# Causal attention layer with score-ranked token selection, GELU feed-forward and normalisation

A Trainium2 kernel in raw Bass, and a series of changes to it. Each change is traced through the code, then its result is given.

The kernel builds a `Table` that assigns projection jobs, attention score pieces, score tiles and value products to numbered beats, and each of the five engines walks the same beats from `T.first` to `T.last` with its own share of the work. `sync` loads and stores tensors by DMA, `scalar` and `vector` split operands into a high and a low part and evacuate PSUM banks, `gpsimd` sets up constants and gathers rows, and `tensor` issues matmuls and transposes into banks of `PS`. Tokens are then ranked by score, listed through an indirect DMA, gathered, and passed through a feed-forward block with two weight matrices. Order across engines comes from counted semaphores alone; within an engine the program order of the beat loop decides which wait is met first.

## The inputs

The reference program's inputs, by name, type and shape:

~~~text
L0_attn_encodings: float32 [8, 1024, 512]
L0_attn_W_attn: float32 [512, 1536]
L0_attn_b_attn: float32 [1536]
L0_attn_W_out: float32 [512, 512]
L0_attn_b_out: float32 [512]
L0_ffn_w_router: float32 [512]
L0_ffn_W1: float32 [512, 2048]
L0_ffn_b1: float32 [2048]
L0_ffn_W2: float32 [2048, 512]
L0_ffn_b2: float32 [512]
~~~

## The kernel

This version passes the check below. Parts that the changes do not touch are left out, as marked.

~~~python
from contextlib import ExitStack
import concourse.bass as bass
from concourse import mybir
F32 = mybir.dt.float32
F32R = mybir.dt.float32r
BF16 = mybir.dt.bfloat16
U32 = mybir.dt.uint32
ALU = mybir.AluOpType
ACT = mybir.ActivationFunctionType
AX = mybir.AxisListType.X
P = 128
B = 8
N = 1024
D = 512
F = 2048
H = 16
HD = 32
HG = 4
KT = D // P
FT = F // P
TT = N // P
SCALE = float(HD) ** -0.5
NEG = -1.0e30
BIG = 3.0e38
EPS = 1e-5
U = 8 * B
BEATS = 16
A_AT = ((0.0, 8.5), (8.5, 30.0))
B_AT = ((28.0, 36.5), (36.5, 58.0))
F_LAG = (1.6, 1.6)
A_BANKS = (0, 1, 2)
B_BANKS = (3, 4)
PV_BANK = 5
D_BANKS = (6, 7)
UP_BANKS = (0, 1)
DOWN_BANK = 2
LAG = 2
FF_PE, FF_ACT, FF_DVE, FF_EVERY = 64 * 16 + 28, 64 * 16 + 31, 64 * 16 + 32, 4
def unit(u):
    return u // 8, u // 2 % 4, u % 2
def ksteps(u):
    return 4 * (u % 2 + 1)
def ksteps_before(u):
    return 12 * (u // 2) + 4 * (u % 2)
def tiles_before(u):
    return 4 * ksteps_before(u)
def chunks(u):
    c = u % 2
    some = [((h_,), qt, 0, 512, 0) for qt in range(4) for h_ in range(4)] if c else []
    last = [((0, 1, 2, 3), 0), ((0, 1), 1), ((2, 3), 1)] + [((h_,), qt) for qt in (2, 3) for h_ in range(4)]
    return some + [(hh, qt, 512 * c, P * (qt + 1), c) for hh, qt in last]
def added(u, k):
    return 10 * (u // 2) + 3 * (u % 2) + k - 1 if 1 <= k < ksteps(u) else None
def added_before(u):
    return 10 * (u // 2) + 3 * (u % 2)
def diag(u, k):
    i = k - 4 * (u % 2)
    return 4 * u + i if i >= 0 else None
def width(u, k):
    return 512 - max(0, k - 4 * (u % 2)) * P
# ... lines 61 to 85 left out
PIECES = {"K": [1] * 12, "Q": [1] * 12, "V": [1] * 12, "O": [1] * 13, "T": [2], "S": [1], "N": [4], "C": [4] * 4}
TICKS = 54
FIRST_SLOT, LAST_SLOT = -2, U + 5
def earliest(job):
    if job[0] == "N":
        return 14 if job[1] % 2 else 10
    if job[0] == "O" and job[1] == B - 1:
        return (8, 0, 4, 8, 12, 0, 4, 8)[job[2]]
    if job[0] == "T":
        return 2 * job[1]
    if job[0] == "S":
        return 7 if job[1] == B - 1 else 0
    return 0
class Table:
    def __init__(self):
# ... lines 101 to 103 left out
        for slot in range(FIRST_SLOT, LAST_SLOT):
# ... lines 105 to 112 left out
            for m in range(BEATS):
# ... lines 114 to 117 left out
                for j, k in self.pieces[n]:
                    if k == 0:
                        self.start[j] = n
                    self.beat[j] = n
        self.streams()
        self.nat, self.packs, self.freed = {}, {}, {}
        for job in self.order:
            if job[0] in "KQ":
                self.nat[job] = len(self.nat)
                n = self.beat[job] + 2
                if job[0] == "K" and job[1] >= 1:
                    i, c = job[1:]
                    last = (2 * i - 3, 7) if c else (2 * i - 3, 3)
# ... lines 131 to 133 left out
        v = a = 0
        for n in range(self.first, self.last):
            for job in self.vector_in(n):
                v += 1
# ... lines 138 to 143 left out
        for job in self.order:
            if job[0] in "KQV":
                self.x_users[self.x_half(job)] = max(self.number[job], self.x_users.get(self.x_half(job), 0))
        self.o_jobs = [j for j in self.order if j[0] == "O"]
        self.o_beat, self.o_conv, self.o_load, self.t_load = {}, {}, {}, {}
        taken = self.first
        for o, j in enumerate(self.o_jobs):
            self.o_beat.setdefault(self.beat[j], []).append(j)
            ready = self.beat["N", 8 * j[1] + 6 + j[2] // 4] + 5
            conv = self.start[j] - 3
            load = self.start[j] - 9
            fetch = max(self.start[j] - 9, ready, taken + 1)
            conv = max(conv, fetch + 2)
            if o >= 1:
                conv = max(conv, self.beat[self.o_jobs[o - 1]])
            if o >= 2:
                load = max(load, self.beat[self.o_jobs[o - 2]] + 6)
            assert conv < self.start[j], (j, self.start[j], conv, fetch, ready, taken)
            taken = conv
            self.o_conv.setdefault(conv, []).append(j)
            self.o_load.setdefault(load, []).append(j)
            self.t_load.setdefault(fetch, []).append(j)
    def streams(self):
        self.tiles, self.formed, self.products = {}, {}, {}
        ring = []
        for u in range(U):
            at, end = A_AT[u % 2]
            some = chunks(u)
            work = [1.3 if len(x[0]) == 4 else 0.8 if x[3] == 384 else 1.0 for x in some]
            for j, x in enumerate(some):
                p = u // 2 * 2 * BEATS + at + (end - at) * sum(work[:j]) / sum(work)
                ring.append((p, ("A", u, j, x)))
            ring.append((u // 2 * 2 * BEATS + end + F_LAG[u % 2], ("F", u)))
            at, end = B_AT[u % 2] if u else (28.0, 36.5)
            work = [168 + 0.87 * width(u, t // 4) for t in range(4 * ksteps(u))]
            for t in range(4 * ksteps(u)):
                p = u // 2 * 2 * BEATS + at + (end - at) * sum(work[:t]) / sum(work)
                self.tiles.setdefault(int(p), []).append((p, (u, t // 4, t % 4)))
                self.formed[u, t // 4] = int(p)
            last = ksteps(u) - 1
            for k in range(ksteps(u)):
                n = self.formed[u, max(k, last) if k == last - 1 else k] + (2 if diag(u, k) is None else 3)
                self.products.setdefault(n, []).append((u, k))
        self.scored = {}
        for b in range(B):
            self.scored[b] = self.beat["O", b, TT - 1] + 9 if b < B - 2 else self.beat["S", b]
            if b < B - 2:
                ring.append((self.scored[b] + 0.9, ("S", b)))
        self.ring, self.ring_no = {}, {}
# ... lines 193 to 195 left out
    def vector_in(self, n):
        now = self.ended.get(n, [])
        return [j for j in self.ended.get(n - 1, []) if j[0] in "KQT"] + [
            j for j in self.ended.get(n - 2, []) if j[0] == "N"] + [j for j in now if j[0] in "OCS"]
    def x_half(self, job):
        if job[0] == "K":
            return job[1] // 4, job[2]
        if job[0] == "Q":
            return job[1] // 8, job[1] % 2
        return job[1] // 2, job[2] // 2
    def ring_in(self, n):
        return [(j, x) for p, j, x in self.ring.get(n, ())]
    def score_tiles(self, n):
        return [x for p, x in self.tiles.get(n, ())]
    def steps_formed(self, n):
        return [x[:2] for x in self.score_tiles(n) if x[2] == 3]
    def pv_steps(self, n):
        return self.products.get(n, [])
def count_ranks(e, s, cs, score, srow, cmpb, t):
    rk = cs["rk"]
    col = score[:, t:t + 1]
    a, b = t * P, t * P + P
    e.tensor_scalar(cmpb[:, a:N], srow[:, a:N], col, None, ALU.is_gt, ALU.add,
                    accum_out=rk[:, 1, t:t + 1]).then_inc(s["v_rank"], 1)
    e.wait_ge(s["v_rank"], cs["rank_n"] + 1)
    if t:
        e.tensor_scalar(cmpb[:, 0:a], srow[:, 0:a], col, None, ALU.is_ge, ALU.add, accum_out=rk[:, 0, t:t + 1])
    e.scalar_tensor_tensor(out=cmpb[:, a:b], in0=srow[:, a:b], scalar=col, in1=cs["ltri"][:], op0=ALU.is_equal,
                           op1=ALU.mult, accum_out=rk[:, 2, t:t + 1]).then_inc(s["v_rank"], 1)
    e.wait_ge(s["v_rank"], cs["rank_n"] + 2)
    cs["rank_n"] += 2
def list_ranks(e, s, cs, b):
    if b >= 2:
        e.wait_ge(s["lst", b % 2], 16 * TT * (b // 2))
    p, rk, rku, lst, sg = b % 2, cs["rk"], cs["rku"], cs["lst"], cs["sg"]
    e.tensor_tensor(rk[:, 1, :], rk[:, 0, :], rk[:, 1, :], ALU.add).then_inc(s["v_rank"], 1)
    e.wait_ge(s["v_rank"], cs["rank_n"] + 1)
    e.tensor_tensor(rk[:, 1, :], rk[:, 1, :], rk[:, 2, :], ALU.add).then_inc(s["v_rank"], 1)
    e.wait_ge(s["v_rank"], cs["rank_n"] + 2)
    cs["rank_n"] += 2
# ... lines 236 to 240 left out
def store_ranks(e, s, cs, b, t, lD):
    p = b % 2
    if t == 0:
        e.wait_ge(s["rank_list"], b + 1)
    e.indirect_dma_start(lD[:, :], bass.IndirectOffsetOnAxis(ap=cs["rku"][:, p, t:t + 1], axis=0),
                         cs["lst"][:, p, t, :], None).then_inc(s["lst", p], 16)
def ff_steps(first, n):
    i, rest = divmod(n - first, FF_EVERY)
    return [i] if n >= first and rest == 0 else []
def ff_later(first, last):
    done = -(-(last - first) // FF_EVERY)
    assert 11 <= done < FT
    return [(b, i) for b in range(B) for i in range(FT + LAG) if b or i >= done]
def layer(nc, s, args, dr, cs, out):
    T = Table()
    x, xt, wqkv, wo, bat, b_out, w_router, W1, b1, W2, b2 = args
    with ExitStack() as st:
        def sb(name, shape, dt):
            return st.enter_context(nc.sbuf_tensor(name, shape, dt))
        with ExitStack() as ff:
            def over(name, shape, dt):
                return ff.enter_context(nc.sbuf_tensor(name, shape, dt))
            def weight(name):
                return over(name, [P, F], F32R)
# ... lines 265 to 278 left out
            G = over("G", [P, 2, 512], F32)
        with ExitStack() as ff:
            def place(name, size):
                ff.enter_context(nc.sbuf_tensor(name, [P, size], F32))
            def raw(name):
                return ff.enter_context(nc.sbuf_tensor(name, [P, F], F32))
            place("r0", 4 * 1024)
            Wo_raw = raw("Wo_raw")
            Wk_raw = ff.enter_context(nc.sbuf_tensor("Wk_raw", [P, 1024], F32))
            Wv_raw = ff.enter_context(nc.sbuf_tensor("Wv_raw", [P, 1024], F32))
            x_raw = ff.enter_context(nc.sbuf_tensor("x_raw", [P, KT, N], F32))
# ... lines 290 to 298 left out
            srow0 = ff.enter_context(nc.sbuf_tensor("srow0", [P, N], F32))
            cmpb0 = ff.enter_context(nc.sbuf_tensor("cmpb0", [P, N], BF16))
        with ExitStack() as ff:
            ff.enter_context(nc.sbuf_tensor("r6", [P, 6 * 1024], F32))
            W1r0, W1r1, W1r2 = [ff.enter_context(nc.sbuf_tensor(f"W1r{k}", [P, F], F32)) for k in range(3)]
# ... lines 304 to 312 left out
        CB = sb("CB", [P, D], F32R)
        Qp = sb("Qp", [98, 4, 4, 512], F32R)
        Kp = sb("Kp", [98, 4, 4, 512], F32R)
        V = sb("V", [P, 6, 2, 256], F32)
# ... lines 317 to 346 left out
        PS = st.enter_context(nc.psum_tensor("PS", [P, 8, 512], F32))
        PO = PS[:, PV_BANK, :]
        bA, sc, sg = cs["battn"], cs["sc"], cs["sg"]
        hD, scD, wD, oD = dr["h"], dr["sc"], dr["wqkv"], dr["o"]
        xr = x.rearrange("b (t p) d -> b t p d", p=P)
        outr = out.rearrange("b (t p) d -> b t p d", p=P)
        outf = out.rearrange("b n d -> (b n) d")
        lD = dr["list"].rearrange("(b r t p) a -> b r p t a", b=B, r=2, p=P)
        def bank(job):
            return PS[:, D_BANKS[T.number[job] % 2], :]
        def done(job):
            return s["d_mm"], T.number[job] + 1
        def freed(job):
            name, value = T.freed[job]
            return s[name], value
        def packed(job):
            return s["nat", T.nat[job] % 3], 48 * (T.nat[job] // 3 + 1)
        def steps_done(u):
            return s["pv"], ksteps_before(u + 1)
        def tiles_read(u, k):
            return s["b_mm"], tiles_before(u) + 4 * k
        def formed(u, k):
            return s["b_exp"], tiles_before(u) + 4 * k + 4
        last_x = max(T.x_users[B - 1, c] for c in range(2))
        last_o = T.number["O", B - 1, TT - 1]
        def x_high(b, c, k):
            return (s["x_hi"], 2 * (2 * b + c - 1) + k // 2 + 1) if b or c else (s["x0_hi"], k + 1)
        def summed(u):
            return done(("N", u))
        def o_number(job):
            return job[1] * TT + job[2]
        def probs(u, k):
            if k == 0:
                return acc[:, u % 2, :, :]
            a = added(u, k) % 3
            return Pm[:, a, :, :] if a < 2 else P3[:, :, :]
        Wkf = [w.rearrange("p j k n -> p (j k n)") for w in Wk]
        Wvf = [w.rearrange("p k n -> p (k n)") for w in Wv]
        load_w = {T.beat["K", i - 1, 1] + 1: i for i in range(1, 4 * B)}
        load_v = {T.beat["V", q - 1, 3] + 1: q for q in range(1, 2 * B)}
        load_x = {BEATS * 8 * b - (21 if c else 30): (b, c) for b in range(1, B) for c in range(2)}
        load_x[-15] = (0, 1)
        w_first, v_first, wo_at = T.beat["K", 0, 0] + 4, -13, 14
        o_beat, o_conv, o_load, t_load = T.o_beat, T.o_conv, T.o_load, T.t_load
        o_store = {}
        for u in range(U):
            o_store.setdefault(T.beat["N", u] + 3, []).append(u)
        sc_beat = {T.scored[b]: b for b in range(B)}
        rank_at = BEATS * (U - 1) - 2
        rank_beat = {rank_at + 2 * t: t for t in range(TT + 1)}
        list_beat = {rank_at + 2 * TT + 1 + t: t for t in range(TT)}
        list_load, gather_beat = rank_at + 3 * TT + 2, rank_at + 3 * TT + 4
        w1_load = {BEATS * (U - 1) - 2: (0, 1, 2), BEATS * (U - 1) + 11: (3,)}
        w1_hi = {BEATS * (U - 1) + 14 + 2 * k: divmod(k, 2) for k in range(8)}
        w1_lo = {BEATS * (U - 1) + 16 + 2 * k: divmod(k, 2) for k in range(8)}
        w2_step = {0: 4, 2: 5, 5: 6, 10: 7}
        copied = {}
        for n in range(T.first, T.last):
            for u, k in T.pv_steps(n):
                if k == ksteps(u) - 1:
                    copied[n] = u
        def sync(e):
            def ff_load(c):
                if c < 4:
                    e.dma_start(ff_raw[c][:, :], W1[c * P:c * P + P, :]).then_inc(s["rw", c], 16)
                else:
                    e.dma_start(ff_raw[c][:, :].rearrange("p (k n) -> p k n", k=4), W2[c - 4]).then_inc(s["rw", c], 16)
            def load_scores(b):
                e.wait_ge(s["rank_list"], b)
                e.wait_ge(s["scd"], 16 * (b + 1))
                e.dma_start(srow7[:, :], scD[b].rearrange("(a n) -> a n", a=1).broadcast_to([P, N])
                            ).then_inc(s["srow7"], 16)
            def load_list(b):
                e.wait_ge(s["lst", b % 2], 16 * TT * (b // 2 + 1))
                if b >= 2:
                    for t in range(4):
                        e.wait_ge(s["fo", t], 16 * (b - 1))
                e.dma_start(li[:, b % 2, :, :], lD[b, 0]).then_inc(s["li", b % 2], 16)
            def x_half(b, c):
                if b:
                    e.wait_ge(s["d_mm"], T.x_users[b - 1, c] + 1)
                e.dma_start(x_raw[:, :, c * 512:c * 512 + 512], xt[b, c]).then_inc(s["xraw", c], 16)
            def w_raw(i):
                if i == 0:
                    e.dma_start(Wk_raw[:, 512:1024], wqkv[0, :, 512:1024]).then_inc(s["w_in"], 16)
                else:
                    e.dma_start(Wk_raw[:, :], wqkv[i]).then_inc(s["w_in"], 16)
            def v_raw(q):
                e.dma_start(Wv_raw[:, :], wqkv[4 + q]).then_inc(s["v_in"], 16)
            def store(item, parts, sem):
                for k in range(2):
                    e.dma_start(wD[item, :, 1024 * k:1024 * k + 1024], parts[k].bitcast(F32)).then_inc(sem, 16)
            def load(item, parts, sem):
                for k in range(2):
                    e.dma_start(parts[k].bitcast(F32), wD[item, :, 1024 * k:1024 * k + 1024]).then_inc(sem, 16)
            e.dma_start(Wk_raw[:, 0:512], wqkv[0, :, 0:512]).then_inc(s["wq_in"], 16)
            for k in range(KT):
                e.dma_start(x_raw[:, k, 0:512], xt[0, 0, :, k, :]).then_inc(s["x0", k], 16)
            w_raw(0)
            e.dma_start(cs["battn"][:], bat).then_inc(s["bias"], 16)
            v_raw(0)
            x_half(0, 1)
            for n in range(T.first, T.last):
                if n == w_first:
                    e.wait_ge(s["w_split"], 2)
                    store(0, Wkf, s["w_st"])
                if n == wo_at:
                    e.dma_start(Wo_raw[:, :], wo).then_inc(s["wo_in"], 16)
                    e.dma_start(wrB[:], w_router.rearrange("(a n) -> a n", a=1).broadcast_to([P, D])
                                ).then_inc(s["rows"], 16)
                    e.dma_start(crow, b_out.rearrange("(a n) -> a n", a=1)).then_inc(s["rows"], 16)
                if n == wo_at + 19:
                    e.wait_ge(s["v_split"], 1)
                    store(4, Wvf, s["v_st"])
                if n in load_x and load_x[n][0] > 0:
                    x_half(*load_x[n])
                if n in load_w:
                    i = load_w[n]
                    e.wait_ge(*done(("K", i - 1, 1)))
                    e.wait_ge(s["w_st"], 32 * min(i, 4))
                    if i < 4:
                        w_raw(i)
                    else:
                        load(i % 4, Wkf, s["w_in"])
                if n in load_v:
                    q = load_v[n]
                    e.wait_ge(*done(("V", q - 1, 3)))
                    e.wait_ge(s["v_st"], 32 * min(q, 2))
                    if q < 2:
                        v_raw(q)
                    else:
                        load(4 + q % 2, Wvf, s["v_in"])
                if n - 7 in load_w and load_w[n - 7] < 4:
                    i = load_w[n - 7]
                    e.wait_ge(s["w_split"], 2 * i + 2)
                    store(i, Wkf, s["w_st"])
                if n - 7 in load_v and load_v[n - 7] < 2:
                    q = load_v[n - 7]
                    e.wait_ge(s["v_split"], q + 1)
                    store(4 + q, Wvf, s["v_st"])
                for a, x_ in T.ring_in(n - 1):
                    if x_[0] == "F":
# ... lines 489 to 556 left out
                if n == FF_DVE:
                    e.wait_ge(*summed(U - 1))
                    ff_load(6)
                    load_scores(1)
                if n == T.beat["O", B - 1, TT - 1] + 1:
                    e.wait_ge(s["d_mm"], last_o + 1)
                    ff_load(7)
# ... lines 564 to 568 left out
        def gpsimd(e):
            e.memset(cs["identf"][:], 0.0).then_inc(s["c0"], 1)
            e.memset(maskA[:], 0.0).then_inc(s["c0"], 1)
            e.memset(cs["half"][:], -0.5).then_inc(s["c0"], 1)
            e.memset(cs["ltri"][:], 1.0).then_inc(s["c0"], 1)
            e.memset(cs["minus"][:], -1.0).then_inc(s["c0"], 1)
            e.wait_ge(s["c0"], 5)
            e.affine_select(out=cs["identf"][:], in_=cs["identf"][:], compare_op=ALU.not_equal, fill=1.0, base=0,
                            pattern=[[-1, P]], channel_multiplier=1).then_inc(s["c0"], 1)
            m = maskA[:, 512 - P:512]
            e.affine_select(out=m, in_=m, compare_op=ALU.is_ge, fill=NEG, base=0,
                            pattern=[[-1, P]], channel_multiplier=1).then_inc(s["c0"], 1)
            e.affine_select(out=cs["ltri"][:], in_=cs["ltri"][:], compare_op=ALU.is_gt, fill=0.0, base=0,
                            pattern=[[-1, P]], channel_multiplier=1).then_inc(s["c0"], 1)
            e.iota(cs["tok"][:], pattern=[[P, TT]], base=0, channel_multiplier=1).then_inc(s["c0"], 1)
            e.memset(CB[:, :].bitcast(F32), 0.0).then_inc(s["ones"], 1)
            e.memset(ones[:, :].bitcast(F32), 1.0).then_inc(s["ones"], 1)
            e.wait_ge(s["ones"], 2)
            e.memset(Kp[96:98, :, :, :].bitcast(F32), 1.0).then_inc(s["ones"], 1)
            links = 0
            def gather(b):
                e.wait_ge(s["li", b % 2], 16 * (b // 2 + 1))
                if b == 1:
                    e.wait_ge(*summed(U - 1))
                if b >= 2:
                    e.wait_ge(s["f2"], 4 * (b - 1))
                for t in range(4):
                    e.indirect_dma_start(hg[b % 2][:, t, :], None, hD[0:b * N + N, :],
                                         bass.IndirectOffsetOnAxis(ap=li[:, b % 2, t, 0:1], axis=0)
                                         ).then_inc(s["hg", b % 2], 16)
            for n in range(T.first, T.last):
                for u, k in T.steps_formed(n):
                    tile = probs(u, k)
# ... lines 602 to 666 left out
        def scalar(e):
            e.preload_act_table_set("natural_log_exp_and_others")
            def split_w(i, parts=(0, 1)):
                for j in parts:
                    o = 512 * j
                    if i == 0 and j == 0:
                        e.wait_ge(s["wq_in"], 16)
                    else:
                        e.wait_ge(s["w_in"], 16 * (i + 1))
                    e.activation(Wkf[0][:, o:o + 512], Wk_raw[:, o:o + 512], ACT.Copy,
                                 scale=1.0 if j else SCALE).then_inc(s["w_hi"], 1)
            def split_v(q):
                e.wait_ge(s["v_in"], 16 * (q + 1))
                e.activation(Wvf[0], Wv_raw[:, :], ACT.Copy).then_inc(s["v_hi"], 1)
            def split_x(b, c, half):
                e.wait_ge(s["xraw", c], 16 * (b + c))
                k, o = 2 * half, c * 512
                e.activation(xT[0][:, k:k + 2, o:o + 512], x_raw[:, k:k + 2, o:o + 512],
                             ACT.Copy).then_inc(s["x_hi"], 1)
            def ff_split(c, a, z):
                e.wait_ge(s["rw", c], 16)
                e.activation(ff_hi[c][:, a:z], ff_raw[c][:, a:z], ACT.Copy).then_inc(s["whi2"], 1)
            def turn(b, t):
                e.wait_ge(s["ht"], 4 * (b - 1) + t + 1)
                e.wait_ge(s["up"], FT * b)
                e.activation(hT[:, 0, :, t * P:t * P + P], PS[:, D_BANKS[t % 2], :].rearrange("p (k n) -> p k n", k=KT),
                             ACT.Copy).then_inc(s["hthi"], 1)
            def ff_step(b, i):
                if i < FT:
                    j = b * FT + i
                    e.wait_ge(s["up"], j + 1)
                    if j == 0:
                        e.wait_ge(s["fc"], 16)
                    if j >= 2:
                        e.wait_ge(s["glo"], j - 1)
                    e.activation(G[:, j % 2, :], PS[:, UP_BANKS[j % 2], :], ACT.Gelu_apprx_tanh,
                                 bias=b1c[:, i:i + 1]).then_inc(s["gelu"], 1)
                if b == 0 and i in w2_step:
                    ff_split(w2_step[i], 0, F)
                if i == FT - 1 and b + 1 < B:
                    for t in range(4):
                        turn(b + 1, t)
            split_w(0, (0,))
            for k in range(KT):
                e.wait_ge(s["x0", k], 16)
                e.activation(xT[0][:, k, 0:512], x_raw[:, k, 0:512], ACT.Copy).then_inc(s["x0_hi"], 1)
            split_w(0, (1,))
            for n in range(T.first, T.last):
# ... lines 715 to 736 left out
                for job in T.ended[n]:
                    if job[0] in "KQ":
# ... lines 739 to 742 left out
                        if j == 0:
                            e.wait_ge(s["b_scaled"], 1)
                        if j >= 3:
                            e.wait_ge(s["nat", j % 3], 48 * (j // 3))
                        e.activation(nat[:, j % 3, 0, :], bank(job), ACT.Identity, bias=bA[:, col:col + 1]).then_inc(s["kq_hi"], 1)
                    elif job[0] == "V":
                        q, tp = job[1:]
# ... lines 750 to 797 left out
                if n in (2 * BEATS + 4, 2 * BEATS + 5):
                    k = 2 * (n - 2 * BEATS - 4)
                    e.wait_ge(s["wo_in"], 16)
                    e.activation(Wo[0][:, k:k + 2, :], Wo_rawk[:, k:k + 2, :], ACT.Copy).then_inc(s["wo_hi"], 1)
                if n in w1_hi:
# ... lines 803 to 808 left out
        def vector(e):
            links = [0]
            def link(ins):
                links[0] += 1
                ins.then_inc(s["v_link"], 1)
            def linked():
                e.wait_ge(s["v_link"], links[0])
# ... lines 816 to 833 left out
            def shift_out(j, u):
                src = PS[0:16, A_BANKS[j % 3], 0:P]
                e.wait_ge(s["a_mm"], j + 1)
                if u:
                    e.wait_ge(s["shift"], 32 * u)
                link(e.tensor_copy(shs[:, 0, :], src))
                linked()
                e.tensor_tensor(shs[:, 1, :], src, shs[:, 0, :].bitcast(F32), ALU.subtract).then_inc(s["a_max"], 1)
            def scores_out(j, b):
                e.wait_ge(s["a_mm"], j + 1)
                if b:
                    e.wait_ge(s["scd"], 16 * b)
                e.tensor_copy(sct[:, :], PS[0:TT, A_BANKS[j % 3], 0:P]).then_inc(s["a_max"], 1)
            def ring_entry(j, x_):
                if x_[0] == "F":
                    shift_out(j, x_[1])
                elif x_[0] == "S":
                    scores_out(j, x_[1])
                else:
                    max_piece(j, *x_[1:])
# ... lines 854 to 897 left out
            def split_w(i, parts=(0, 1)):
                for j in parts:
                    o = 512 * j
                    e.wait_ge(s["w_hi"], 2 * i + j + 1)
                    e.scalar_tensor_tensor(out=Wkf[1][:, o:o + 512], in0=Wk_raw[:, o:o + 512],
                                           scalar=1.0 if j else SCALE, in1=Wkf[0][:, o:o + 512].bitcast(F32),
                                           op0=ALU.mult, op1=ALU.subtract).then_inc(s["w_split"], 1)
            def split_v(q):
                e.wait_ge(s["v_hi"], q + 1)
                e.tensor_tensor(Wvf[1], Wv_raw[:, :], Wvf[0].bitcast(F32), ALU.subtract).then_inc(s["v_split"], 1)
            def split_x(b, c, k):
                o = c * 512
                e.wait_ge(*x_high(b, c, k))
                e.tensor_tensor(xT[1][:, k, o:o + 512], x_raw[:, k, o:o + 512],
                                xT[0][:, k, o:o + 512].bitcast(F32), ALU.subtract).then_inc(s["x_lo"], 1)
            def ff_split(c, a, z, number):
                e.wait_ge(s["whi2"], number)
                e.tensor_tensor(ff_lo[c][:, a:z], ff_raw[c][:, a:z], ff_hi[c][:, a:z].bitcast(F32),
                                ALU.subtract).then_inc(s["wlo2"], 1)
            def turn(b, t):
                e.wait_ge(s["hthi"], 4 * (b - 1) + t + 1)
                dst = hT[:, 0, :, t * P:t * P + P]
                e.tensor_tensor(hT[:, 1, :, t * P:t * P + P], PS[:, D_BANKS[t % 2], :].rearrange("p (k n) -> p k n", k=KT),
                                dst.bitcast(F32), ALU.subtract).then_inc(s["htlo"], 1)
            def take(b):
                if b == 0:
                    e.wait_ge(s["fc"], 32)
                for t in range(4):
                    e.wait_ge(s["dn"], 4 * (FT * b + FT - 1) + t + 1)
                    if b:
                        e.wait_ge(s["fo", t], 16 * b)
                    e.tensor_tensor(ys[t], PS[:, DOWN_BANK + t, :], b2B[:], ALU.add).then_inc(s["f1"], 1)
            def add_up(b):
                for t in range(4):
                    e.wait_ge(s["f1"], 4 * b + t + 1)
                    e.scalar_tensor_tensor(out=ys[t], in0=ys[t], scalar=li[:, b % 2, t, 1:2].bitcast(F32),
                                           in1=hg[b % 2][:, t, :], op0=ALU.mult, op1=ALU.add).then_inc(s["f2"], 1)
            def measure(b):
                for t in range(4):
                    e.wait_ge(s["f2"], 4 * b + t + 1)
                    e.bn_stats(st2[:, t, :], ys[t]).then_inc(s["fst"], 1)
                for t in range(4):
                    e.wait_ge(s["fst"], 4 * b + t + 1)
                    e.bn_aggr(mv2[:, t, :], st2[:, t, :]).then_inc(s["fmv"], 1)
            def normalise(b):
                for t in range(4):
                    e.wait_ge(s["frs"], 4 * b + t + 1)
                    e.tensor_scalar(ys[t], ys[t], mv2[:, t, 0:1], rs2[:, t, 0:1], ALU.subtract,
                                    ALU.mult).then_inc(s["f3"], 1)
            def ff_step(b, i):
                if i < FT:
                    j = b * FT + i
                    e.wait_ge(s["gelu"], j + 1)
                    if j == 0:
                        e.wait_ge(*summed(U - 1))
                    if j >= 3:
                        e.wait_ge(s["dn"], 4 * (j - 2))
                    e.tensor_copy(Gs[:, j % 3, 0, :], G[:, j % 2, :]).then_inc(s["ghi"], 1)
                    e.wait_ge(s["ghi"], j + 1)
                    e.tensor_tensor(Gs[:, j % 3, 1, :], G[:, j % 2, :], Gs[:, j % 3, 0, :].bitcast(F32),
                                    ALU.subtract).then_inc(s["glo"], 1)
                if b == 0 and i in w2_step:
                    c = w2_step[i]
                    ff_split(c, 0, F, 8 + c - 3)
                if i == FT - 1 and b + 1 < B:
                    for t in range(4):
                        turn(b + 1, t)
                if b + 1 < B:
                    r = i if b else i - 3
                    if r == 0:
                        e.wait_ge(s["srow7"], 16 * (b + 1))
                    if 0 <= r < TT:
                        count_ranks(e, s, cs, sc[:, b + 1, :], srow7, cmpb7, r)
                    elif r == TT:
                        list_ranks(e, s, cs, b + 1)
                if i == FT + LAG - 1:
                    take(b)
                if b and i < 3:
                    (add_up, measure, normalise)[i](b - 1)
            e.memset(cs["rk"][:, 0, 0:1], 0.0).then_inc(s["rk0"], 1)
            split_w(0, (0,))
            for k in range(KT):
                split_x(0, 0, k)
            split_w(0, (1,))
            e.wait_ge(s["bias"], 16)
            e.tensor_scalar(bA[:, 0:4], bA[:, 0:4], SCALE, None, ALU.mult).then_inc(s["b_scaled"], 1)
            for n in range(T.first, T.last):
                if n == 0:
                    e.wait_ge(s["c0"], 9)
                    e.wait_ge(s["ones"], 3)
                    e.wait_ge(s["rk0"], 1)
                some = T.ring_in(n)
                todo = T.vector_in(n)
                if n == v_first:
                    split_v(0)
                for x_ in some[:1]:
                    ring_entry(*x_)
                for job in todo:
                    evacuate(job)
                for x_ in some[1:]:
                    ring_entry(*x_)
                for j in o_conv.get(n - 1, ()):
                    o = o_number(j)
                    t = j[2]
                    e.wait_ge(s["os_hi"], o + 1)
                    e.tensor_tensor(Os[:, 1, :, :], Ot[:, :, :], Os[:, 0, :, :].bitcast(F32),
# ... lines 1004 to 1025 left out
                for k in range(KT):
                    if n - 6 - k in load_x:
                        split_x(*load_x[n - 6 - k], k)
                if n - 5 in load_w and load_w[n - 5] < 4:
                    split_w(load_w[n - 5])
                if n - 5 in load_v and load_v[n - 5] < 2:
                    split_v(load_v[n - 5])
                if n in (2 * BEATS + 6, 2 * BEATS + 7):
# ... lines 1034 to 1047 left out
        def tensor(e):
            def wait_ready(job):
                kind, d = job[0], T.number[job]
                if job == ("Q", 0):
                    e.wait_ge(s["w_hi"], 1)
                elif kind in "KQV":
                    b, c = T.x_half(job)
# ... lines 1055 to 1063 left out
                elif kind == "C":
                    e.wait_ge(s["wo_in"], 16)
                    e.wait_ge(s["bias"], 16)
                elif kind == "T":
                    e.wait_ge(s["hg", 0], 64)
# ... lines 1069 to 1077 left out
            def dense(job, k):
# ... lines 1079 to 1081 left out
                if kind in "KQ":
# ... lines 1083 to 1085 left out
                    if job == ("Q", 0):
# ... lines 1087 to 1090 left out
                        elif kt == 0:
                            e.wait_ge(s["w_split"], 1)
                    ins = e.matmul(to, Wk[wh][:, 1 if kind == "K" else 0, kt, :], xT[xh][:, kt, c * 512:c * 512 + 512],
                                   start=k == 0, stop=k == 11)
# ... lines 1095 to 1123 left out
            def a_piece(j, u, m, piece):
                hh, qt, k0, w, part = piece
                c, i = u % 2, u // 2
                if m == 0:
                    e.wait_ge(*packed(("Q", u)))
                    e.wait_ge(*packed(("K", i, 0)))
                    if u == 0:
                        e.wait_ge(s["c0"], 9)
                if c and m == 16:
                    e.wait_ge(*packed(("K", i, 1)))
# ... lines 1134 to 1140 left out
            def transpose_maxima(j, u):
                e.wait_ge(s["a_max"], T.ring_no["A", u, len(chunks(u)) - 1] + 1)
                e.wait_ge(s["a_max"], j - 2)
                e.transpose(PS[0:16, A_BANKS[j % 3], 0:P], nm[:, u % 2, u % 2, :, :].rearrange("p h t -> p (h t)"),
                            cs["identf"][:]).then_inc(s["a_mm"], 1)
            def transpose_scores(j, b):
                e.wait_ge(s["score"], TT * (b + 1))
                e.wait_ge(s["a_max"], j - 2)
                e.transpose(PS[0:TT, A_BANKS[j % 3], 0:P], sc[:, b, :], cs["identf"][:]).then_inc(s["a_mm"], 1)
            def ring_entry(j, x_):
                if x_[0] == "F":
                    transpose_maxima(j, x_[1])
                elif x_[0] == "S":
                    transpose_scores(j, x_[1])
                else:
                    a_piece(j, *x_[1:])
# ... lines 1157 to 1182 left out
            def turn(b, t):
                e.wait_ge(s["hg", b % 2], 64 * (b // 2 + 1))
                i = 4 * (b - 1) + t
                if i < 2:
                    e.wait_ge(*freed(T.order[-1 - i]))
                else:
                    e.wait_ge(s["htlo"], i - 1)
                for k in range(KT):
                    ins = e.transpose(PS[:, D_BANKS[t % 2], k * P:k * P + P], hg[b % 2][:, t, k * P:k * P + P],
                                      cs["identf"][:])
                ins.then_inc(s["ht"], 1)
# ... lines 1194 to 1208 left out
            def down(b, f):
                j = b * FT + f
                e.wait_ge(s["glo"], j + 1)
                if j == 0:
                    e.wait_ge(s["b_exp"], tiles_before(U))
                    e.wait_ge(s["o_cp"], U)
                if b == 0 and f % 4 == 0:
                    e.wait_ge(s["wlo2"], 9 + f // 4)
                for t in range(4):
                    if f == 0 and b:
                        e.wait_ge(s["f1"], 4 * (b - 1) + t + 1)
                    for n_, (gh, wh) in enumerate(((0, 0), (1, 0), (0, 1))):
                        ins = e.matmul(PS[:, DOWN_BANK + t, :], Gs[:, j % 3, gh, t * P:t * P + P],
                                       W2p[wh][f // 4][:, f % 4, :], start=f == 0 and n_ == 0,
                                       stop=f == FT - 1 and n_ == 2)
                    ins.then_inc(s["dn"], 1)
            def ff_step(b, i):
                if i < FT:
                    up(b, i)
                if FT - 1 <= i <= FT and b + 1 < B:
                    for t in range(2):
                        turn(b + 1, 2 * (i - FT + 1) + t)
                if i >= LAG:
                    down(b, i - LAG)
            for n in range(T.first, T.last):
                if n == 0:
                    e.wait_ge(s["ones"], 3)
                for i in ff_steps(FF_PE, n):
                    ff_step(0, i)
                pieces = [x_ for x_ in T.pieces[n] if x_[0][0] != "N"]
                todo = [(p - n, 0, (j, x_)) for p, j, x_ in T.ring.get(n, ())]
                todo += [(p - n, 1, x_) for p, x_ in T.tiles.get(n, ())]
                todo += [((2 * i + 1) / (2 * len(pieces)), 2, x_) for i, x_ in enumerate(pieces)]
                todo += [(1, 2, x_) for x_ in T.pieces[n] if x_[0][0] == "N"]
                todo += [(2, 3, x_) for x_ in T.pv_steps(n)]
                for p, kind, x_ in sorted(todo):
                    (ring_entry, b_tile, dense, pv)[kind](*x_)
            for b, i in ff_later(FF_PE, T.last):
                ff_step(b, i)
        with nc.Block() as block:
            block.sync(sync)
            block.gpsimd(gpsimd)
            block.scalar(scalar)
            block.vector(vector)
            block.tensor(tensor)
SEMAPHORES = ("c0", "bias", "b_scaled", "wq_in", "x0_hi", "rk0", "w_in", "w_hi", "w_split", "w_st", "v_in", "v_hi", "v_split", "v_st", "wo_in",
              "wo_hi", "wo_lo", "x_hi", "x_lo", "ones", "rows", "d_mm", "ev_v", "ev_a", "kq_hi", "a_mm", "a_max",
              "shift", "b_mm", "b_exp", "keep", "padd", "pv", "o_cp", "nln", "rinv", "ot", "os_hi", "os",
              "lmva", "rs", "hset", "oset", "score", "sge", "sig", "scd", "srow", "srow7", "rank_list", "v_link", "v_rank", "p_link",
              "wlo2", "whi2", "fc", "f1", "f2", "f3", "fmv", "fst", "frs", "f_link", "ht", "t_hi", "hthi", "htlo", "up", "gelu",
              "ghi", "glo", "dn")
SLOTTED = {"xraw": 2, "of_st": 2, "nat": 3, "ost": 2, "hst": 2, "xb": 2, "lst": 2, "x0": 4, "rw": 8, "li": 2, "hg": 2, "fo": 4}
def program(nc, x, xt, wqkv, wo, bat, b_out, w_router, W1, b1, W2, b2, out):
    dr = {
        "wqkv": nc.dram_tensor("wqkv_s", [6, P, 2048], F32).ap(),
        "h": nc.dram_tensor("h_s", [B * N, D], F32).ap(),
        "list": nc.dram_tensor("list_s", [B * N, 2], U32).ap(),
        "sc": nc.dram_tensor("sc_s", [B, N], F32).ap(),
        "o": nc.dram_tensor("o_s", [B, P, KT, N], F32).ap(),
    }
    with ExitStack() as ctx:
        s = {name: ctx.enter_context(nc.semaphore("s_" + name)) for name in SEMAPHORES}
        for name, n in SLOTTED.items():
            for k in range(n):
                s[name, k] = ctx.enter_context(nc.semaphore(f"s_{name}_{k}"))
        def sb(name, shape, dt):
            return ctx.enter_context(nc.sbuf_tensor(name, shape, dt))
        cs = {
# ... lines 1277 to 1279 left out
            "sc": sb("sc", [P, B, TT], F32), "sg": sb("sg", [P, B, TT], F32),
            "rk": sb("rk", [P, 3, TT], F32), "rku": sb("rku", [P, 2, TT], U32), "lst": sb("lst", [P, 2, TT, 2], U32),
            "rank_n": 0,
        }
        layer(nc, s, (x, xt, wqkv, wo, bat, b_out, w_router, W1, b1, W2, b2), dr, cs, out)
def kernel(**inputs):
    import numpy as np
# ... lines 1287 to 1292 left out
    bqk = ba[0:2 * D].reshape(8, 4, HD).transpose(2, 1, 0).reshape(P, 8)
    laid = [("x", x), ("xt", x.reshape(B, 2, 512, KT, P).transpose(0, 1, 4, 3, 2)),
            ("wqkv", np.concatenate([qk, v])), ("wo", inputs["L0_attn_W_out"].reshape(KT, P, D).transpose(1, 0, 2)
                                                .reshape(P, KT * D)),
            ("bat", np.concatenate([bqk, ba[2 * D:].reshape(4, P).transpose(1, 0)], axis=1)),
# ... lines 1298 to 1302 left out
    for name, a in laid:
        a = np.ascontiguousarray(a)
        arrays[f"in_{name}"] = a
        args.append(nc.dram_tensor(f"in_{name}", a.shape, mb.dt.from_np(a.dtype), kind="ExternalInput").ap())
    args.append(nc.dram_tensor("out_0", (8, 1024, 512), mb.dt.float32, kind="ExternalOutput").ap())
# ... lines 1308 to 1311 left out
~~~

## The check

Each version is built for the chip and then run in the instruction-level simulator with its race detector on. The run must end, and the outputs must be finite and agree with the reference within bounds. A version can fail by a data race (a PSUM bank conflict among them), a semaphore race, a deadlock, NaN or inf, wrong values, a read of memory that it has not written, or a refusal by the build. The simulator fills memory that was never written with NaN and refuses most reads of bytes that still belong to an earlier tile.

## Change 1, to the kernel above

This one passes the check and is taken as given; some later changes start from it.

~~~diff
--- before.py
+++ after.py
@@ -174,7 +174,7 @@
                 p = u // 2 * 2 * BEATS + at + (end - at) * sum(work[:j]) / sum(work)
                 ring.append((p, ("A", u, j, x)))
             ring.append((u // 2 * 2 * BEATS + end + F_LAG[u % 2], ("F", u)))
-            at, end = B_AT[u % 2] if u else (28.0, 36.5)
+            at, end = B_AT[u % 2] if u else (15.0, 27.0)
             work = [168 + 0.87 * width(u, t // 4) for t in range(4 * ksteps(u))]
             for t in range(4 * ksteps(u)):
                 p = u // 2 * 2 * BEATS + at + (end - at) * sum(work[:t]) / sum(work)
~~~

## Change 2, on top of change 1

~~~diff
--- before.py
+++ after.py
@@ -455,7 +455,7 @@
                     e.dma_start(wrB[:], w_router.rearrange("(a n) -> a n", a=1).broadcast_to([P, D])
                                 ).then_inc(s["rows"], 16)
                     e.dma_start(crow, b_out.rearrange("(a n) -> a n", a=1)).then_inc(s["rows"], 16)
-                if n == wo_at + 19:
+                if n == wo_at + 2:
                     e.wait_ge(s["v_split"], 1)
                     store(4, Wvf, s["v_st"])
                 if n in load_x and load_x[n][0] > 0:
~~~

The change makes `sync` store the first split of `Wvf` at `wo_at + 2` instead of `wo_at + 19`, that is, at beat 16 instead of 33. Two things are to be checked: whether `v_split` reaches 1 without needing anything that `sync` issues after this wait, and whether the store's `v_st` increments still precede the wait that guards the reload of `Wv_raw` and `Wvf`.

`v_raw(0)` is issued before the loop of `sync` and adds 16 to `v_in`, the count that `split_v(0)` in `scalar` waits for. `vector` calls its own `split_v(0)` at `n == v_first`, beat -13, waits for `v_hi` at 1 and raises `v_split` to 1. In its prologue `vector` waits for `w_hi`, `x0_hi` and `bias`, all fed by start-up loads. The earliest key of `load_x` is -15, so the `split_x` of the beat loop first runs at beat -9, behind the call. The chain draws on loads that `sync` issues long before beat 16, and the wait is met.

`store(4, Wvf, s["v_st"])` issues two DMAs of 16, which makes 32, the count that `load_v` asks for at `q` = 1. The version it starts from ends with this store at beat 33, so `load_v[1]` lies at 33 or later. Beat 16 is still ahead of it. `v_split` at 1 follows `v_hi` at 1, so both parts of `Wvf` are complete when stored, and `v_raw(1)` overwrites `Wv_raw` only behind the count of 32.

Verdict: it passes the check.

Result: the version passed the check.

## Change 3, on top of change 1

~~~diff
--- before.py
+++ after.py
@@ -974,7 +974,7 @@
                     take(b)
                 if b and i < 3:
                     (add_up, measure, normalise)[i](b - 1)
-            e.memset(cs["rk"][:, 0, 0:1], 0.0).then_inc(s["rk0"], 1)
+            e.memset(cs["rk"][:, 0, 0:1], 0.0).then_inc(s["ones"], 1)
             split_w(0, (0,))
             for k in range(KT):
                 split_x(0, 0, k)
~~~

The change makes the `rk` memset at the start of `vector` increment `ones` instead of `rk0`. Two things are to be checked: whether the wait of `vector` for 1 on `rk0` at beat 0 still has an instruction that satisfies it, and whether the waits for 2 and 3 on `ones` still imply that the `gpsimd` memsets of `CB`, `ones` and `Kp` have finished.

`vector` waits for `e.wait_ge(s["rk0"], 1)` at beat 0. The printed increment of `rk0` was the memset that the diff redirects, so this wait has lost its source and `vector` would stop there. That is one fault, and it lies behind the operand splits and the `bias` wait, in the beat loop.

`ones` now has increments from two engines: the `rk` memset, which is the first instruction of `vector` and waits for nothing, and the memsets of `CB`, `ones` and `Kp` in `gpsimd`. In `gpsimd` stands `e.wait_ge(s["ones"], 2)`, ahead of the `Kp` memset. The value 2 can come from `CB` plus `ones`, as intended, or from the `rk` memset plus `CB`, with the `ones` memset still running. No wait orders the two engines here, so a count of 2 no longer names a fixed pair. The waits for 3 at beat 0 suffer likewise: `rk`, `CB` and `ones` make 3 before `Kp` is written.

The ambiguous wait is in the prologue, while a deadlock appears only once nothing can move. The semaphore race is met first.

Verdict: it fails with a semaphore race.

Result: the version failed with a semaphore race.

~~~text
SemaphoreRace: Pool (I-1932) waits for semaphore $119 s_ones >= 2, which can be met by DVE (I-10711) (incremented it to 1), Pool (I-1929) (incremented it to 2) and also by Pool (I-1929) (incremented it to 2), Pool (I-1930) (incremented it to 3): on hardware the wait may pass after either.
~~~

## Change 4, on top of change 2

~~~diff
--- before.py
+++ after.py
@@ -583,7 +583,7 @@
             e.iota(cs["tok"][:], pattern=[[P, TT]], base=0, channel_multiplier=1).then_inc(s["c0"], 1)
             e.memset(CB[:, :].bitcast(F32), 0.0).then_inc(s["ones"], 1)
             e.memset(ones[:, :].bitcast(F32), 1.0).then_inc(s["ones"], 1)
-            e.wait_ge(s["ones"], 2)
+            e.memset(cs["rk"][:, 0, 0:1], 0.0).then_inc(s["ones"], 1)
             e.memset(Kp[96:98, :, :, :].bitcast(F32), 1.0).then_inc(s["ones"], 1)
             links = 0
             def gather(b):
~~~

The change replaces the wait for 2 on `ones` in `gpsimd` with a memset of `rk[:, 0, 0:1]` that increments `ones`, ahead of the `Kp` memset. Two things are to be checked: whether a count of 3 on `ones` guarantees that `Kp[96:98]` is written before `tensor` and `vector` proceed, and whether this memset is ordered against the memset of the same bytes in `vector`.

`gpsimd` now raises `ones` four times, by `CB`, `ones`, `rk` and `Kp` in that order, while `tensor` and `vector` still wait for 3 at beat 0. The first three memsets make 3 before `Kp[96:98]` is written, so the count no longer covers `Kp`. The removed wait also leaves the `Kp` memset unordered against the Pool memsets in front of it. These are faults of their own, but both concern the `Kp` memset, which follows the `rk` memset in the program.

The `rk` memset writes `cs["rk"][:, 0, 0:1]`. `vector` writes the same bytes with its first instruction, which raises `rk0`. The prologue of `gpsimd` waits only for 5 on `c0`, which its own memsets supply, and never for `rk0`. `vector` waits for nothing ahead of its own memset. Neither engine waits for the other, so two writes of the same bytes stand unordered.

Both store 0.0, so these bytes alone would end the same on a chip; the check refuses the unordered pair. The `rk` memset is issued ahead of `Kp`, and this race is met first.

Verdict: it fails with a data race.

Result: the version failed with a data race.

~~~text
RaceCondition: Single-core race (core 0)
WRITE(rk) without proper synchronization with prior op WRITE(rk) which is DVE instruction #1, but this WRITE is only synchronized with DVE instructions through #0.
Prior Instruction I-10711 : DVE Memset out=[dt.float32@rk_set:[[24, 128], [1, 1]]] mode=Const constant=0  update:S[s_rk0]++1
Current Instruction I-1931 :  PL Memset out=[dt.float32@rk_set:[[24, 128], [1, 1]]] mode=Const constant=0  update:S[s_ones]++1
~~~
